# First-turn low halves of h moved to the vector engine; scalar and vector order of the prologue and the turn body rearranged

A Trainium2 kernel in raw Bass, reviewed for correctness before it was run.

## The reference

~~~python
import numpy as np
import jax
import jax.numpy as jnp
def _softmax(x, axis=-1):
    return jax.nn.softmax(x, axis=axis)
def _gelu(x):
    return jax.nn.gelu(x, approximate=True)
def _silu(x):
    return jax.nn.silu(x)
def _sigmoid(x):
    return jax.nn.sigmoid(x)
def _layernorm(x, axis=-1, eps=1e-05):
    m = jnp.mean(x, axis=axis, keepdims=True)
    v = jnp.var(x, axis=axis, keepdims=True)
    return (x - m) / jnp.sqrt(v + eps)
def _scatter_add(tgt, idx, src, axis=0):
    return tgt.at[idx].add(src)
def _segment_sum(src, seg, n):
    return jax.ops.segment_sum(src, seg, n)
kernel_name = 'mk_adj_preln_d2_adj_r2_e7982d'
def setup_inputs(seed: int=0):
    np.random.seed(seed)
    _w = jnp.asarray
    def _rec_inputs():
        import jax
        import jax.numpy as jnp
        _gk = jax.random.key(seed)
        x = -0.0001538 + 1 * jax.random.normal(jax.random.fold_in(_gk, 1), (128, 64, 384), jnp.float32)
        _a = jax.random.bernoulli(jax.random.fold_in(_gk, 2), 0.0625, (128, 64, 64))
        adj = _a.astype(jnp.int32)
        return (x, adj)
    x, adj = _rec_inputs()
    def _L0_gnn_setup():
        import jax, jax.numpy as jnp
        import numpy as np
        D = 384
        NEG = -1000000000.0
        key = jax.random.key(seed)
        ks = jax.random.split(key, 12)
        B, N = (8, 512)
        x = jax.random.normal(ks[0], (B, N, D), dtype=jnp.float32)
        section_mask_full = jax.random.randint(ks[1], (B, N, N), 0, 2, dtype=jnp.int32)
        sentence_mask_full = jax.random.randint(ks[2], (B, N, N), 0, 2, dtype=jnp.int32)
        s = 1.0 / np.sqrt(D)
        W1 = jax.random.normal(ks[3], (D, D), dtype=jnp.float32) * s
        b1 = jnp.zeros((D,), dtype=jnp.float32)
        W2 = jax.random.normal(ks[4], (D, D), dtype=jnp.float32) * s
        b2 = jnp.zeros((D,), dtype=jnp.float32)
        W3 = jax.random.normal(ks[5], (D, D), dtype=jnp.float32) * s
        b3 = jnp.zeros((D,), dtype=jnp.float32)
        W4 = jax.random.normal(ks[6], (D, D), dtype=jnp.float32) * s
        b4 = jnp.zeros((D,), dtype=jnp.float32)
        return {'x': x, 'section_mask_full': section_mask_full, 'sentence_mask_full': sentence_mask_full, 'W1': W1, 'b1': b1, 'W2': W2, 'b2': b2, 'W3': W3, 'b3': b3, 'W4': W4, 'b4': b4}
    _L0_gnn_all = _L0_gnn_setup()
    _L0_gnn_in = {k: v for k, v in _L0_gnn_all.items() if k in ('W1', 'b1', 'W2', 'b2', 'W3', 'b3', 'W4', 'b4')}
    del _L0_gnn_all
    def _L1_gnn_setup():
        import jax, jax.numpy as jnp
        import numpy as np
        B, L, H = (8, 128, 384)
        R = 128
        NUM_REL = 80
        NUM_BASE = NUM_REL // 2
        key = jax.random.key(seed)
        ks = jax.random.split(key, 12)
        s = 0.02
        E = jax.random.normal(ks[3], (NUM_REL, R), jnp.float32) * s
        E = E.at[0].set(0.0)
        return {'hidden_states': jax.random.normal(ks[0], (B, L, H), jnp.float32), 'heads': jax.random.randint(ks[1], (B, L, L), 0, 2), 'rels': jax.random.randint(ks[2], (B, L, L), 0, NUM_BASE), 'E': E, 'Wadj': jax.random.normal(ks[4], (H, H), jnp.float32) * s, 'badj': jnp.zeros((H,), jnp.float32), 'Wrev': jax.random.normal(ks[5], (H, H), jnp.float32) * s, 'brev': jnp.zeros((H,), jnp.float32), 'Wself': jax.random.normal(ks[6], (H, H), jnp.float32) * s, 'bself': jnp.zeros((H,), jnp.float32), 'Wr': jax.random.normal(ks[7], (H, R), jnp.float32) * s, 'br': jnp.zeros((H,), jnp.float32), 'Wrr': jax.random.normal(ks[8], (H, R), jnp.float32) * s, 'brr': jnp.zeros((H,), jnp.float32)}
    _L1_gnn_all = _L1_gnn_setup()
    _L1_gnn_in = {k: v for k, v in _L1_gnn_all.items() if k in ('E', 'Wadj', 'badj', 'Wrev', 'brev', 'Wself', 'bself', 'Wr', 'br', 'Wrr', 'brr')}
    del _L1_gnn_all
    return {'x': x, 'adj': adj, 'L0_gnn_W1': _L0_gnn_in['W1'], 'L0_gnn_b1': _L0_gnn_in['b1'], 'L0_gnn_W2': _L0_gnn_in['W2'], 'L0_gnn_b2': _L0_gnn_in['b2'], 'L0_gnn_W3': _L0_gnn_in['W3'], 'L0_gnn_b3': _L0_gnn_in['b3'], 'L0_gnn_W4': _L0_gnn_in['W4'], 'L0_gnn_b4': _L0_gnn_in['b4'], 'L1_gnn_E': _L1_gnn_in['E'], 'L1_gnn_Wadj': _L1_gnn_in['Wadj'], 'L1_gnn_badj': _L1_gnn_in['badj'], 'L1_gnn_Wrev': _L1_gnn_in['Wrev'], 'L1_gnn_brev': _L1_gnn_in['brev'], 'L1_gnn_Wself': _L1_gnn_in['Wself'], 'L1_gnn_bself': _L1_gnn_in['bself'], 'L1_gnn_Wr': _L1_gnn_in['Wr'], 'L1_gnn_br': _L1_gnn_in['br'], 'L1_gnn_Wrr': _L1_gnn_in['Wrr'], 'L1_gnn_brr': _L1_gnn_in['brr']}
def reference(x, adj, L0_gnn_W1, L0_gnn_b1, L0_gnn_W2, L0_gnn_b2, L0_gnn_W3, L0_gnn_b3, L0_gnn_W4, L0_gnn_b4, L1_gnn_E, L1_gnn_Wadj, L1_gnn_badj, L1_gnn_Wrev, L1_gnn_brev, L1_gnn_Wself, L1_gnn_bself, L1_gnn_Wr, L1_gnn_br, L1_gnn_Wrr, L1_gnn_brr):
    import jax
    import jax.numpy as jnp
    def _L0_gnn_ref(x, section_mask_full, sentence_mask_full, W1, b1, W2, b2, W3, b3, W4, b4):
        import jax, jax.numpy as jnp
        import numpy as np
        D = 384
        NEG = -1000000000.0
        sec = section_mask_full.astype(x.dtype)
        sen = sentence_mask_full.astype(x.dtype)
        mask0 = section_mask_full == 0
        mask1 = section_mask_full == 1
        q = x @ W1.T + b1
        k = x @ W2.T + b2
        att = jnp.einsum('bnd,bmd->bnm', q, k) / 28.0
        dia_att = jax.nn.softmax(jnp.where(mask0, NEG, att), axis=2)
        prior_att = jax.nn.softmax(jnp.where(mask0, NEG, 2.0 * sec + 4.0 * sen), axis=2)
        fusion_att = jax.nn.softmax(jnp.where(mask0, NEG, dia_att * prior_att), axis=2)
        g_x1 = jnp.einsum('bnm,bmd->bnd', fusion_att, x) @ W3.T + b3
        no_self_att = jax.nn.softmax(jnp.where(mask1, NEG, att), axis=2)
        g_x2 = jnp.einsum('bnm,bmd->bnd', no_self_att, g_x1) @ W4.T + b4
        return g_x1 + g_x2
    def _L1_gnn_ref(hidden_states, heads, rels, E, Wadj, badj, Wrev, brev, Wself, bself, Wr, br, Wrr, brr):
        import jax, jax.numpy as jnp
        import numpy as np
        B, L, H = (8, 128, 384)
        R = 128
        NUM_REL = 80
        NUM_BASE = NUM_REL // 2
        hs = hidden_states
        adj = heads.astype(hs.dtype)
        radj = jnp.swapaxes(adj, 1, 2)
        deg = adj.sum(-1)
        rdeg = radj.sum(-1)
        deg_c = jnp.where(deg > 0, deg, 1.0)
        rdeg_c = jnp.where(rdeg > 0, rdeg, 1.0)
        ctx = jnp.matmul(adj, hs @ Wadj.T + badj) / deg_c[..., None]
        ctx = ctx + jnp.matmul(radj, hs @ Wrev.T + brev) / rdeg_c[..., None]
        ctx = ctx + hs @ Wself.T + bself
        agg = jnp.einsum('bij,bijr->bir', adj, E[rels])
        rel = agg @ Wr.T + br * deg[..., None]
        rr = jnp.swapaxes(rels, 1, 2) + NUM_BASE
        rr = jnp.where(rr > NUM_BASE, rr, 0)
        ragg = jnp.einsum('bij,bijr->bir', radj, E[rr])
        rel = rel + ragg @ Wrr.T + brr * rdeg[..., None]
        return ctx + rel
    h = jnp.maximum(_layernorm(x, axis=-1), 0.0)
    x = x + _L0_gnn_ref(h, adj, adj, L0_gnn_W1, L0_gnn_b1, L0_gnn_W2, L0_gnn_b2, L0_gnn_W3, L0_gnn_b3, L0_gnn_W4, L0_gnn_b4)
    h = jnp.maximum(_layernorm(x, axis=-1), 0.0)
    x = x + _L1_gnn_ref(h, adj, adj, L1_gnn_E, L1_gnn_Wadj, L1_gnn_badj, L1_gnn_Wrev, L1_gnn_brev, L1_gnn_Wself, L1_gnn_bself, L1_gnn_Wr, L1_gnn_br, L1_gnn_Wrr, L1_gnn_brr)
    return x
_drawn_inputs = setup_inputs
def setup_inputs(seed=0):
    import zlib
    import numpy as np
    out = dict(_drawn_inputs(seed))
    spreads = {'L0_gnn_b1': (0.0, 0.8),
     'L0_gnn_b2': (0.0, 0.8),
     'L0_gnn_b3': (0.0, 0.1),
     'L0_gnn_b4': (0.0, 0.1),
     'L1_gnn_badj': (0.0, 0.1),
     'L1_gnn_brev': (0.0, 0.1),
     'L1_gnn_bself': (0.0, 0.1),
     'L1_gnn_br': (0.0, 0.1),
     'L1_gnn_brr': (0.0, 0.1)}
    factors = {'L0_gnn_W1': 5.242,
     'L0_gnn_W2': 5.11,
     'L1_gnn_E': 2.862,
     'L1_gnn_Wr': 4.793,
     'L1_gnn_Wrr': 4.059}
    for name, (base, spread) in spreads.items():
        noise = np.random.default_rng([zlib.crc32(name.encode()), seed]).standard_normal(out[name].shape)
        drawn = base * np.exp(spread * noise) if base else spread * noise
        out[name] = jnp.asarray(drawn.astype(out[name].dtype))
    for name, factor in factors.items():
        out[name] = (out[name] * factor).astype(out[name].dtype)
    return out
~~~

## The kernel before

This version passed the check below.

Parts that the change does not touch are left out, as marked.

~~~python
from contextlib import ExitStack
import concourse.bass as bass
from concourse import mybir
F32 = mybir.dt.float32
F32R = mybir.dt.float32r
F16 = mybir.dt.float16
I32 = mybir.dt.int32
ALU = mybir.AluOpType
ACT = mybir.ActivationFunctionType
AX = mybir.AxisListType
P = 128
GRAPHS, N, D = 128, 64, 384
TILES = 4
W = TILES * P
ST = GRAPHS * N // W
C = D // P
R = 128
REL, REL_REV = 1, 41
EPS = 1e-5
H_SCALE = 64.0
F_SCALE = 1024.0
ATT_SCALE = 1.0 / (28.0 * H_SCALE * H_SCALE)
BIG = 1e9 / ATT_SCALE
LO = 32
J_YZ = 0
J_T = (6, 7, 13)
J_X1 = (8, 9, 11, 12)
J_ADJT = 10
J_ATT = 13
J_AGG = (14, 15, 16, 20, 21, 22)
J_H2T = 17
J_SELF, J_ADJ, J_REV = (25, 26, 29, 34), (23, 27, 30, 35), (24, 28, 31, 39)
J_FT, J_AT = 32, 33
J_HT = 36
N_SELF, N_ADJ, N_REV = (3, 4, 7, 10), (1, 5, 8, 11), (2, 6, 9, 12)
class Turn:
    def __init__(self, it, u):
        self.it, self.u = it, u
    def plus(self, n):
        return Turn(self.it, self.u + n)
    @property
    def par(self):
# ... lines 43 to 48 left out
    def dma(self, per, k):
        return (self.it + self.u // 2) * (16 * per) + 16 * k
def wait(eng, sem, value):
    if isinstance(value, int) and value <= 0:
        return
    eng.wait_ge(sem, value)
def build(nc, x, adj, w0, b0, E, w1, b1, Wr, br, Wrr, brr, out):
# ... lines 56 to 60 left out
    with ExitStack() as ctx:
        def sb(name, shape, dt=F32):
            return ctx.enter_context(nc.sbuf_tensor(name, shape, dt))
        def sem(name):
            return ctx.enter_context(nc.semaphore(name))
        bank = [ctx.enter_context(nc.psum_tensor(f"bank{i}", [P, 512], F32)) for i in range(8)]
        def ps(job, n=512):
            return bank[job % 8][:, 0:n]
        names = ("G", "W34T", "W3T", "WadjT", "WrevT", "WselfT")
        w_hi = {k: sb(k + "_hi", [P, C, D], F32R) for k in names}
        w_lo = {k: sb(k + "_lo", [P, C, D], F32R) for k in names}
# ... lines 72 to 89 left out
        h = sb("h", [P, TILES, D])
        h_parts = sb("h_parts", [P, 2, TILES, 2, D], F16)
        h2_parts = sb("h2_parts", [P, TILES, 2, D], F16)
        hT = sb("hT", [P, C, W])
# ... lines 94 to 131 left out
        AT = sb("AT", [P, TILES, P])
# ... lines 133 to 147 left out
        c_in, r_in = sem("c_in"), sem("r_in")
        ident_ready, consts_ready, zeros_ready = sem("ident_ready"), sem("consts_ready"), sem("zeros_ready")
        prep_dve, prep_full, prep_hi, prep_lo = sem("prep_dve"), sem("prep_full"), sem("prep_hi"), sem("prep_lo")
        yz_full = sem("yz_full")
        hT_full = sem("hT_full")
        t_full = sem("t_full")
        x1_full = sem("x1_full")
        adjT_full = sem("adjT_full")
        drow_full = sem("drow_full")
        att_full = sem("att_full")
        h2T_full = sem("h2T_full")
        agg_full = sem("agg_full")
        out_full = sem("out_full")
        fT_full = sem("fT_full")
        aT_full = sem("aT_full")
        af_full = sem("af_full")
        s_yz_hi = sem("s_yz_hi")
        s_hT_hi = sem("s_hT_hi")
        s_tT = sem("s_tT")
        s_h2 = sem("s_h2")
        s_h2_hi = sem("s_h2_hi")
        s_adjT = sem("s_adjT")
        s_drow = sem("s_drow")
        s_h2T_hi = sem("s_h2T_hi")
        s_agg_hi = sem("s_agg_hi")
        s_sc = sem("s_sc")
        s_exp = sem("s_exp")
        s_zexp = sem("s_zexp")
        s_h = sem("s_h")
        s_h_hi = sem("s_h_hi")
        s_h_lo = sem("s_h_lo")
        s_fT_hi = sem("s_fT_hi")
        s_AT = sem("s_AT")
        s_af_hi = sem("s_af_hi")
        v_yz_lo = sem("v_yz_lo")
        v_hT_lo = sem("v_hT_lo")
        v_x1 = sem("v_x1")
        v_st = sem("v_st")
        v_mv = sem("v_mv")
        v_ve = sem("v_ve")
        v_nmr = sem("v_nmr")
        v_h2_lo = sem("v_h2_lo")
        v_h2T_lo = sem("v_h2T_lo")
        v_agg_lo = sem("v_agg_lo")
        v_adj = sem("v_adj")
        v_dcol = sem("v_dcol")
        v_a = sem("v_a")
        v_f = sem("v_f")
        v_An = sem("v_An")
        v_Fn = sem("v_Fn")
        v_st0 = sem("v_st0")
        v_mv0 = sem("v_mv0")
        v_ve0 = sem("v_ve0")
        v_nmr0 = sem("v_nmr0")
        v_fT_lo = sem("v_fT_lo")
        v_af_lo = sem("v_af_lo")
        v_out_step = sem("v_out_step")
        v_out = sem("v_out")
        g_xb = sem("g_xb")
        g_rstd = sem("g_rstd")
        g_rstd0 = sem("g_rstd0")
        g_h_lo = sem("g_h_lo")
        g_hT = sem("g_hT")
        FULL = {"G": 1, "W4T": 4, "b1W2": 7, "bias": 8, "W34T": 9, "W3T": 12, "WrT": 15, "WrrT": 16,
                "WadjT": 17, "WrevT": 20, "rows": 23, "WselfT": 24}
        PREP_BANK = {"G": (0, 1, 2), "W4T": (3, 6, 7), "b1W2": (4,), "bias": (4,), "W34T": (0, 1, 3),
                     "W3T": (2, 5, 6), "WrT": (7,), "WrrT": (4,), "WadjT": (0, 1, 3), "rows": (5,),
                     "WrevT": (2, 6, 7), "WselfT": (3, 4, 5)}
        def prep_bank(name, c=0, n=D):
            return bank[PREP_BANK[name][c]][:, 0:n]
        block = ctx.enter_context(nc.Block())
        def turns(eng, body, last):
            body(Turn(0, 0))
            body(Turn(0, 1))
            with eng.Fori(1, ST // 2 - 1) as it:
                body(Turn(it, 0))
                body(Turn(it, 1))
            body(Turn(ST // 2 - 1, 0))
            last(Turn(ST // 2 - 1, 1))
        def graph(g):
            return slice(g * N, (g + 1) * N)
        def is_last(t, ahead):
            return isinstance(t.it, int) and t.index + ahead >= ST
        @block.sync
        def _(sp):
# ... lines 233 to 240 left out
            for c in range(C):
                for to, w in ((W1n, W1), (W2n, W2)):
                    sp.dma_start(to[:, c], w[c * P:(c + 1) * P]).then_inc(w12_in[c], 16)
            load(Turn(0, 0))
            sp.dma_start(W4n, natural(W4)).then_inc(w_in["W4"], 16)
            for k in range(2):
# ... lines 247 to 252 left out
            sp.dma_start(W3n[:], natural(W3)).then_inc(w_in["W3"], 16)
            load_adj(Turn(0, 0))
            load_adj(Turn(0, 1))
            for k, w in enumerate((Wr, Wrr)):
                sp.dma_start(WrN[:, k], w.rearrange("(c p) r -> p c r", p=P)).then_inc(r_in, 16)
# ... lines 258 to 263 left out
            sp.wait_ge(prep_full, FULL["W4T"] + 2)
            load(Turn(0, 1))
            sp.wait_ge(prep_full, FULL["b1W2"])
            sp.dma_start(W2n, natural(Wrev)).then_inc(w_in["Wrev"], 16)
            sp.wait_ge(prep_full, FULL["W3T"] + 2)
            sp.dma_start(W3n[:], natural(Wself)).then_inc(w_in["Wself"], 16)
            def turn(t):
                if not is_last(t, 2):
                    sp.wait_ge(g_xb, t.count(4, 4))
                    load(t.plus(2))
                    sp.wait_ge(v_adj, t.count(10, 1))
                    load_adj(t.plus(2))
                for i in range(TILES):
                    wait(sp, v_out, t.count(4, i + 1))
                    sp.dma_start(out_v[t.index][:, i], x1[:, t.par, i]).then_inc(out_sent[t.par], 16)
            turns(sp, turn, turn)
            for par in range(2):
                sp.wait_ge(out_sent[par], 16 * TILES * ST // 2)
        @block.gpsimd
        def _(pool):
            nc.gpsimd.memset(id32[:], 0.0).then_inc(zeros_ready, 1)
            nc.gpsimd.memset(id16[:], 0.0).then_inc(zeros_ready, 1)
            pool.wait_ge(zeros_ready, 2)
            for m in (id32, id16):
                nc.gpsimd.affine_select(out=m[:], in_=m[:], compare_op=ALU.not_equal, fill=1.0, base=0,
                                        pattern=[[-1, P]], channel_multiplier=1).then_inc(ident_ready, 1)
            nc.gpsimd.memset(minus_half[:], -0.5).then_inc(consts_ready, 1)
            nc.gpsimd.memset(relL[:], 0.0).then_inc(consts_ready, 1)
            nc.gpsimd.memset(rows_b[:], 0.0).then_inc(consts_ready, 1)
            nc.gpsimd.memset(An[:], 0.0).then_inc(consts_ready, 1)
            nc.gpsimd.memset(dcol[:], 0.0).then_inc(consts_ready, 1)
            pool.wait_ge(consts_ready, 5)
            nc.gpsimd.memset(dcol[:, :, 0:2, 4], 1.0).then_inc(consts_ready, 1)
            def rstd_of(t, ready, signal, ln, part):
                pool.wait_ge(*ready)
                nc.gpsimd.tensor_tensor(rstd[:, ln, part], ve[:, ln, part], minus_half[:, part],
                                        ALU.pow).then_inc(signal, 1)
            def norm0(t):
                wait(pool, s_h_hi, t.count(2, 0))
                rstd_of(t, (v_ve0, t.count(1, 1)), g_rstd0, 0, slice(0, TILES))
            def low_h(t):
                pool.wait_ge(s_h_hi, t.count(2, 2))
                pool.wait_ge(hT_full, t.count(3, 3))
                for g in range(2):
                    nc.gpsimd.tensor_tensor(h[graph(g)], h[graph(g)], h_parts[graph(g), t.par, :, g],
                                            ALU.subtract).then_inc(g_h_lo, 1)
                    pool.wait_ge(g_h_lo, t.count(2, g + 1))
            def add_bias(t):
                wait(pool, out_sent[t.par], t.dma(4, 0))
                pool.wait_ge(x_in[t.par], t.dma(1, 1))
                for i in range(TILES):
                    nc.gpsimd.tensor_tensor(x1[:, t.par, i], xin[:, t.par, i], bias0[:], ALU.add).then_inc(g_xb, 1)
            def join_hT(t):
                for c in range(C):
                    pool.wait_ge(v_hT_lo, t.count(3, c + 1))
                    wait(pool, att_full, t.count(1, 0))
                    nc.gpsimd.tensor_tensor(hT[:, c], hT_hi[:, c].bitcast(F32), hT_lo[:, c].bitcast(F32),
                                            ALU.add).then_inc(g_hT, 1)
            def turn(t):
                if not is_last(t, 1):
                    low_h(t.plus(1))
                    join_hT(t.plus(1))
                for i in range(TILES):
                    rstd_of(t, (v_ve, t.count(4, i + 1)), g_rstd, 1, slice(i, i + 1))
                if not is_last(t, 2):
                    norm0(t.plus(2))
                if not is_last(t, 1):
                    add_bias(t.plus(1))
            pool.wait_ge(consts_ready, 1)
            norm0(Turn(0, 0))
            join_hT(Turn(0, 0))
            norm0(Turn(0, 1))
            low_h(Turn(0, 0))
            pool.wait_ge(prep_full, FULL["rows"])
            pool.wait_ge(prep_dve, 9)
            add_bias(Turn(0, 0))
            turns(pool, turn, turn)
        @block.scalar
        def _(act):
            def norm0(t):
                act.wait_ge(x_in[t.par], t.dma(1, 1))
                act.wait_ge(v_nmr0, t.count(1, 1))
                wait(act, v_h2_lo, t.count(8, -8))
                wait(act, s_h_lo, t.count(2, 0))
                for i in range(TILES):
                    nc.scalar.activation(h[:, i], xin[:, t.par, i], ACT.Relu, bias=nmr[:, 0, i:i + 1],
                                         scale=rstd[:, 0, i:i + 1]).then_inc(s_h, 1)
            def high_h(t, g):
                act.wait_ge(s_h, t.count(4, 4))
                nc.scalar.activation(h_parts[graph(g), t.par, :, g], h[graph(g)], ACT.Copy).then_inc(s_h_hi, 1)
            def place_low_h(t):
                act.wait_ge(g_h_lo, t.count(2, 2))
                for g in range(2):
                    nc.scalar.activation(h_parts[graph(1 - g), t.par, :, g], h[graph(g)], ACT.Copy).then_inc(s_h_lo, 1)
            def copy_hT(t):
                for c in range(C):
                    act.wait_ge(hT_full, t.count(3, c + 1))
                    nc.scalar.activation(hT_hi[:, c], ps(J_HT + c), ACT.Copy).then_inc(s_hT_hi, 1)
            def copy_tT(t, c):
                act.wait_ge(t_full, t.count(3, c + 1))
                nc.scalar.activation(tT[:, c], ps(J_T[c]), ACT.Identity,
                                     bias=tb[:, c:c + 1]).then_inc(s_tT, 1)
            def copy_adjT(t):
                act.wait_ge(v_dcol, t.count(11, 1))
                nc.scalar.activation(adj_b[:, t.par, :, 0:P],
                                     bank[J_ADJT % 8][:].bitcast(F16)[:, 0:W].rearrange("p (t i) -> p t i", t=TILES),
                                     ACT.Copy).then_inc(s_adjT, 1)
            def copy_drow(t):
                act.wait_ge(drow_full, t.count(1, 1))
                nc.scalar.activation(drow[:, t.par], bank[J_ADJT % 8][0:64].bitcast(F16)[:, W:2 * W],
                                     ACT.Copy).then_inc(s_drow, 1)
            def norm1(t, i):
                act.wait_ge(v_nmr, t.count(4, i + 1))
                if i == 0 and not is_last(t, 1):
                    wait(act, s_h_lo, t.plus(1).count(2, 2))
                nc.scalar.activation(h[:, i], x1[:, t.par, i], ACT.Relu, bias=nmr[:, 1, i:i + 1],
                                     scale=rstd[:, 1, i:i + 1]).then_inc(s_h2, 1)
                act.wait_ge(s_h2, t.count(4, i + 1))
                for g in range(2):
                    nc.scalar.activation(h2_parts[graph(g), i, g], h[graph(g), i], ACT.Copy).then_inc(s_h2_hi, 1)
            def copy_scores(t):
                act.wait_ge(att_full, t.count(1, 1))
                for g in range(2):
                    r = slice(g * N, (g + 1) * N)
                    last = nc.scalar.activation(sc[r], bank[J_ATT % 8][r].rearrange("p (t j) -> p t j", t=TILES)[:, :, r],
                                                ACT.Copy)
                last.then_inc(s_sc, 1)
            def exp_scores(t):
                act.wait_ge(v_a, t.count(3, 3))
                nc.scalar.activation(e[:], a[:], ACT.Exp, scale=ATT_SCALE).then_inc(s_exp, 1)
            def exp_fusion(t):
                act.wait_ge(v_f, t.count(8, 5))
                nc.scalar.activation(zx[:], z[:], ACT.Exp).then_inc(s_zexp, 1)
            def copy_fT(t):
                act.wait_ge(fT_full, t.count(1, 1))
                nc.scalar.activation(fa_hi[:, :, 0:P], ps(J_FT).rearrange("p (t i) -> p t i", t=TILES),
                                     ACT.Copy, scale=F_SCALE).then_inc(s_fT_hi, 1)
                act.wait_ge(aT_full, t.count(1, 1))
                nc.scalar.activation(AT[:], ps(J_AT).rearrange("p (t i) -> p t i", t=TILES),
                                     ACT.Copy).then_inc(s_AT, 1)
            def copy_af(t):
                act.wait_ge(af_full, t.count(1, 1))
                nc.scalar.activation(fa_hi[:, :, P:2 * P], ps(J_AT).rearrange("p (t i) -> p t i", t=TILES),
                                     ACT.Copy, scale=F_SCALE).then_inc(s_af_hi, 1)
            def pair(job):
                return bank[job % 8][:].rearrange("p (t i) -> p t i", t=2)
            def turn(t):
                n = t.plus(1)
                more = not is_last(t, 1)
                for k in range(2 * C):
                    act.wait_ge(yz_full, t.count(6, k + 1))
                    nc.scalar.activation(yz_hi[:, k // 2, 2 * (k % 2):2 * (k % 2) + 2], pair(J_YZ + k), ACT.Copy,
                                         scale=1.0 / (H_SCALE * F_SCALE)).then_inc(s_yz_hi, 1)
                if more:
                    copy_tT(n, 0)
                    copy_tT(n, 1)
                    place_low_h(n)
                norm1(t, 0)
                norm1(t, 1)
                if more:
                    copy_adjT(n)
                if more:
                    copy_tT(n, 2)
                norm1(t, 2)
                if more:
                    copy_drow(n)
                norm1(t, 3)
                def copy_agg(k):
                    act.wait_ge(agg_full, t.count(6, k + 1))
                    nc.scalar.activation(yz_hi[:, k % C, 2 * (k // C):2 * (k // C) + 2], pair(J_AGG[k]),
                                         ACT.Copy).then_inc(s_agg_hi, 1)
                if more:
                    copy_scores(n)
                for k in range(C):
                    copy_agg(k)
                for c in range(C):
                    act.wait_ge(h2T_full, t.count(3, c + 1))
                    nc.scalar.activation(hT_hi[:, c], ps(J_H2T + c), ACT.Copy).then_inc(s_h2T_hi, 1)
                for k in range(C, 2 * C):
                    copy_agg(k)
                more2 = not is_last(t, 2)
                if more2:
                    norm0(t.plus(2))
                if more:
                    exp_scores(n)
                if more2:
                    high_h(t.plus(2), 0)
                if more:
                    exp_fusion(n)
                if more2:
                    high_h(t.plus(2), 1)
                if more:
                    copy_fT(n)
                    copy_af(n)
                if not is_last(t, 2):
                    copy_hT(t.plus(2))
            def copy_weight(name, chunks=range(C)):
                for c in chunks:
                    act.wait_ge(prep_full, FULL[name] + c)
                    nc.scalar.activation(w_hi[name][:, c], prep_bank(name, c), ACT.Copy).then_inc(prep_hi, 1)
            first = Turn(0, 0)
            copy_weight("G")
            norm0(first)
            copy_hT(first)
            high_h(first, 0)
            high_h(first, 1)
            act.wait_ge(prep_dve, 4)
            for c in range(C):
                copy_tT(first, c)
            copy_adjT(first)
            copy_scores(first)
            copy_drow(first)
            copy_weight("W34T", (0,))
            exp_scores(first)
            copy_weight("W34T", (1,))
            exp_fusion(first)
            copy_weight("W34T", (2,))
            copy_weight("W3T")
            place_low_h(first)
            norm0(Turn(0, 1))
            high_h(Turn(0, 1), 0)
            high_h(Turn(0, 1), 1)
            copy_weight("WadjT")
            copy_weight("WrevT")
            copy_fT(first)
            copy_weight("WselfT")
            copy_af(first)
            copy_hT(Turn(0, 1))
            turns(act, turn, turn)
        @block.vector
        def _(dve):
            def norm0_stats(t):
                dve.wait_ge(x_in[t.par], t.dma(1, 1))
                for i in range(TILES):
                    nc.vector.bn_stats(st6[:, 0, i], xin[:, t.par, i]).then_inc(v_st0, 1)
                dve.wait_ge(v_st0, t.count(4, 4))
                nc.vector.memset(spacer[:], 0.0)
                for i in range(TILES):
                    nc.vector.bn_aggr(mv[:, 0, i], st6[:, 0, i]).then_inc(v_mv0, 1)
                dve.wait_ge(v_mv0, t.count(4, 4))
                wait(dve, g_rstd0, t.count(1, 0))
                nc.vector.tensor_scalar(ve[:, 0], mv[:, 0, :, 1], EPS, H_SCALE ** -2, ALU.add,
                                        ALU.mult).then_inc(v_ve0, 1)
            def norm0_shift(t):
                dve.wait_ge(g_rstd0, t.count(1, 1))
                wait(dve, s_h, t.count(4, 0))
                nc.vector.scalar_tensor_tensor(out=nmr[:, 0], in0=mv[:, 0, :, 0], scalar=-1.0, in1=rstd[:, 0],
                                               op0=ALU.mult, op1=ALU.mult).then_inc(v_nmr0, 1)
            def split_hT(t, c):
                dve.wait_ge(s_hT_hi, t.count(3, c + 1))
                nc.vector.tensor_tensor(hT_lo[:, c], ps(J_HT + c), hT_hi[:, c].bitcast(F32),
                                        ALU.subtract).then_inc(v_hT_lo, 1)
            def masks(t):
                adj_f = mask[:, 0:TILES]
# ... lines 518 to 522 left out
                for g in range(2):
                    for to in range(2):
                        nc.vector.tensor_copy(adj_b[graph(to), t.par, :, P + g * N:P + (g + 1) * N],
                                              mask[graph(g), 0:TILES]).then_inc(v_adj, 1)
                nc.vector.tensor_scalar(mask[:, TILES:], adj_f, -1.0, 1.0, ALU.mult, ALU.add).then_inc(v_adj, 1)
                nc.vector.tensor_scalar(neg[:, 0:TILES], adj_f, -1.0, BIG, ALU.add, ALU.mult).then_inc(v_adj, 1)
                nc.vector.tensor_scalar(neg[:, TILES:], adj_f, -BIG, None, ALU.mult).then_inc(v_adj, 1)
                nc.vector.tensor_reduce(deg[:, 0], adj_f, AX.X, ALU.add).then_inc(v_adj, 1)
            def degrees(t):
# ... lines 532 to 536 left out
                for g in range(2):
                    last = nc.vector.tensor_reduce(deg[graph(g), 1], adjT[graph(g), :, g], AX.X, ALU.add)
                last.then_inc(v_dcol, 1)
                done(1)
# ... lines 541 to 573 left out
            def split_h2(t, i, graphs=range(2)):
                for g in graphs:
                    dve.wait_ge(s_h2_hi, t.count(8, 2 * i + g + 1))
                    nc.vector.tensor_tensor(h2_parts[graph(1 - g), i, g], h[graph(g), i], h2_parts[graph(g), i, g],
                                            ALU.subtract).then_inc(v_h2_lo, 1)
            def shift_scores(t):
                dve.wait_ge(s_sc, t.count(1, 1))
# ... lines 581 to 588 left out
                nc.vector.tensor_tensor(a[:], a[:], amax[:].unsqueeze(2).broadcast_to([P, 2 * TILES, N]),
                                        ALU.subtract).then_inc(v_a, 1)
            def weights(t):
                dve.wait_ge(s_exp, t.count(1, 1))
# ... lines 593 to 619 left out
            def split_fa(t, job, hi_ready, part, signal):
                dve.wait_ge(hi_ready, t.count(1, 1))
                nc.vector.scalar_tensor_tensor(out=fa_lo[:, :, part], in0=ps(job).rearrange("p (t i) -> p t i", t=TILES),
                                               scalar=F_SCALE, in1=fa_hi[:, :, part], op0=ALU.mult,
                                               op1=ALU.subtract).then_inc(signal, 1)
            def result(t, i):
                result_self(t, i)
# ... lines 627 to 645 left out
            def split_yz(t, k):
                dve.wait_ge(s_yz_hi, t.count(6, k + 1))
                part = slice(2 * (k % 2), 2 * (k % 2) + 2)
                nc.vector.scalar_tensor_tensor(out=yz_lo[:, k // 2, part],
                                               in0=bank[(J_YZ + k) % 8][:].rearrange("p (t i) -> p t i", t=2),
                                               scalar=1.0 / (H_SCALE * F_SCALE), in1=yz_hi[:, k // 2, part].bitcast(F32),
                                               op0=ALU.mult, op1=ALU.subtract).then_inc(v_yz_lo, 1)
            def split_agg(t, k):
                dve.wait_ge(s_agg_hi, t.count(6, k + 1))
                part = slice(2 * (k // C), 2 * (k // C) + 2)
                nc.vector.tensor_tensor(yz_lo[:, k % C, part], bank[J_AGG[k] % 8][:].rearrange("p (t i) -> p t i", t=2),
                                        yz_hi[:, k % C, part].bitcast(F32), ALU.subtract).then_inc(v_agg_lo, 1)
            def split_h2T(t, c):
                dve.wait_ge(s_h2T_hi, t.count(3, c + 1))
                nc.vector.tensor_tensor(hT_lo[:, c], ps(J_H2T + c), hT_hi[:, c].bitcast(F32),
                                        ALU.subtract).then_inc(v_h2T_lo, 1)
            def turn(t):
                n, m = t.plus(1), t.plus(2)
                more, more2 = not is_last(t, 1), not is_last(t, 2)
                for k in range(2 * C):
                    split_yz(t, k)
                if more:
                    masks(n)
                if more2:
                    norm0_stats(m)
                residual0(t, 0)
                norm1_shift(t, 0)
                residual0(t, 1)
                split_h2(t, 0, (0,))
                norm1_shift(t, 1)
                split_h2(t, 0, (1,))
                residual0(t, 2)
                split_h2(t, 1, (0,))
                norm1_shift(t, 2)
                split_h2(t, 1, (1,))
                if more:
                    degrees(n)
                residual0(t, 3)
                split_h2(t, 2, (0,))
                norm1_shift(t, 3)
                split_h2(t, 2, (1,))
                split_h2(t, 3)
                for k in range(C):
                    split_agg(t, k)
                for c in range(C):
                    split_h2T(t, c)
                if more2:
                    norm0_shift(m)
                for k in range(C, 2 * C):
                    split_agg(t, k)
                if more:
                    edge_rows(n)
                    shift_scores(n)
                result_self(t, 0)
                if more:
                    weights(n)
                result_adj(t, 0)
                if more:
                    off_edge_weights(n)
                result_rev(t, 0)
                if more:
                    fusion(n)
                result(t, 1)
                result(t, 2)
                if more:
                    split_fa(n, J_FT, s_fT_hi, slice(0, P), v_fT_lo)
                result_self(t, 3)
                result_adj(t, 3)
                if more:
                    split_fa(n, J_AT, s_af_hi, slice(P, 2 * P), v_af_lo)
                if more2:
                    split_hT(m, 0)
                result_rev(t, 3)
                if more2:
                    split_hT(m, 1)
                    split_hT(m, 2)
            def split_weight(name, chunks=range(C)):
                for c in chunks:
                    dve.wait_ge(prep_hi, names.index(name) * C + c + 1)
                    nc.vector.tensor_tensor(w_lo[name][:, c], prep_bank(name, c), w_hi[name][:, c].bitcast(F32),
                                            ALU.subtract).then_inc(prep_lo, 1)
            first = Turn(0, 0)
            norm0_stats(first)
            norm0_shift(first)
            split_weight("G")
            for c in range(C):
                dve.wait_ge(prep_full, FULL["W4T"] + c)
                nc.vector.tensor_copy(W4T[:, c], prep_bank("W4T", c)).then_inc(prep_dve, 1)
            dve.wait_ge(prep_full, FULL["b1W2"])
            nc.vector.tensor_scalar(tb[:], prep_bank("b1W2", n=C), H_SCALE, None, ALU.mult).then_inc(prep_dve, 1)
            for c in range(C):
                split_hT(first, c)
            masks(first)
            dve.wait_ge(c_in, 16 * 6)
            dve.wait_ge(consts_ready, 6)
            nc.vector.tensor_copy(b3m[:], b3c[:].unsqueeze(2).broadcast_to([P, C, P])).then_inc(prep_dve, 1)
            for k in range(2):
                nc.vector.tensor_copy(relL[:, k, k:k + LO + 1:LO],
                                      relE[:, k:k + 1].broadcast_to([P, 2])).then_inc(prep_dve, 1)
            nc.vector.tensor_tensor(bias0[:], bias0[:], b4bc[:], ALU.add).then_inc(prep_dve, 1)
            norm0_stats(Turn(0, 1))
            norm0_shift(Turn(0, 1))
            degrees(first)
            edge_rows(first)
            dve.wait_ge(prep_full, FULL["bias"])
            dve.wait_ge(prep_dve, 8)
            nc.vector.tensor_tensor(bias0[:], prep_bank("bias"), bias0[:], ALU.add).then_inc(prep_dve, 1)
            shift_scores(first)
            split_weight("W34T", (0,))
            weights(first)
            off_edge_weights(first)
            split_weight("W34T", (1,))
            fusion(first)
            split_weight("W34T", (2,))
            split_weight("W3T")
            for k, w in enumerate(("WrT", "WrrT")):
                dve.wait_ge(prep_full, FULL[w])
                nc.vector.tensor_copy(WrTs[:, k], prep_bank(w)).then_inc(prep_dve, 1)
            split_weight("WadjT")
            dve.wait_ge(r_in, 16 * 12)
            dve.wait_ge(prep_full, FULL["rows"])
            nc.vector.tensor_tensor(rows[:], prep_bank("rows")[0:64], rows_b[:], ALU.add).then_inc(prep_dve, 1)
            split_weight("WrevT")
# ... lines 769 to 771 left out
            for c in range(C):
                split_hT(Turn(0, 1), c)
            dve.wait_ge(prep_dve, 12)
            nc.vector.tensor_scalar(rows[:], rows[:], H_SCALE, None, ALU.mult).then_inc(prep_dve, 1)
# ... lines 776 to 779 left out
            nc.vector.tensor_tensor(rank[LO:64], rows[LO:64], rows_r[LO:64].bitcast(F32),
                                    ALU.subtract).then_inc(prep_dve, 1)
            turns(dve, turn, turn)
        @block.tensor
        def _(pe):
# ... lines 785 to 845 left out
                group(ps(J_SELF[i], D), sum(g, [(drow[:, t.par, chunk(i)], rank[:])])).then_inc(out_full, 1)
            def neighbours_job(i, job, part, w):
                g = [three(yz_hi[:, c, i, part], yz_lo[:, c, i, part], w_hi[w][:, c], w_lo[w][:, c]) for c in range(C)]
                group(ps(job, D), sum(g, [])).then_inc(out_full, 1)
            def adj_job(i):
                neighbours_job(i, J_ADJ[i], slice(0, P), "WadjT")
            def rev_job(i):
                neighbours_job(i, J_REV[i], slice(P, 2 * P), "WrevT")
            def yz_job(t, k):
                for half in range(2):
                    i, c = 2 * (k % 2) + half, k // 2
                    to, hi, lo = (v.rearrange("p (m t) -> p m t", m=2) for v in (
                        ps(J_YZ + k)[:, half * 2 * P:(half + 1) * 2 * P], fa_hi[:, i], fa_lo[:, i]))
                    for g in range(2):
                        parts = h_parts[:, t.par, i, g, chunk(c)]
                        last = group(to[:, :, graph(g)], [(parts, hi[:, :, graph(g)]), (parts, lo[:, :, graph(g)])])
                last.then_inc(yz_full, 1)
            def agg_job(t, k):
                for half in range(2):
                    i, c = 2 * (k // C) + half, k % C
                    to, adjs = (v.rearrange("p (m t) -> p m t", m=2) for v in (
                        ps(J_AGG[k])[:, half * 2 * P:(half + 1) * 2 * P], adj_b[:, t.par, i]))
                    for g in range(2):
                        last = group(to[:, :, graph(g)], [(h2_parts[:, i, g, chunk(c)], adjs[:, :, graph(g)])])
                last.then_inc(agg_full, 1)
            def turn(t):
                n, m = t.plus(1), t.plus(2)
                more, more2 = not is_last(t, 1), not is_last(t, 2)
                pe.wait_ge(v_fT_lo, t.count(1, 1))
                pe.wait_ge(v_af_lo, t.count(1, 1))
                pe.wait_ge(s_h_lo, t.count(2, 2))
                for k in range(2 * C):
                    if k == 2:
                        wait(pe, v_out, t.count(4, 0))
                    if k >= 4 and more:
                        pe.wait_ge(v_hT_lo, n.count(3, k - 3))
                    yz_job(t, k)
                if more:
                    t_job(n, 0)
                    t_job(n, 1)
                pe.wait_ge(v_yz_lo, t.count(6, 6))
                x1_job(t, 0)
                x1_job(t, 1)
                if more:
                    adjT_job(n)
                x1_job(t, 2)
                x1_job(t, 3)
                if more:
                    t_job(n, 2)
                    drow_job(n)
                pe.wait_ge(s_adjT, t.count(1, 1))
                pe.wait_ge(v_adj, t.count(10, 6))
                pe.wait_ge(v_h2_lo, t.count(8, 4))
                for k in range(C):
                    agg_job(t, k)
                if more:
                    att_job(n)
                if more:
                    pe.wait_ge(s_drow, n.count(1, 1))
                pe.wait_ge(v_x1, t.count(4, 3))
                for i in range(TILES):
# ... lines 907 to 912 left out
                for k in range(C, 2 * C):
                    if k == 4 and more:
                        pe.wait_ge(s_sc, n.count(1, 1))
                    if k == 5:
# ... lines 917 to 933 left out
                rev_job(2)
                if more:
                    fT_job(n)
                pe.wait_ge(v_out, t.count(4, 2))
                self_job(t, 3)
                adj_job(3)
                if more:
                    af_job(n)
                pe.wait_ge(v_out, t.count(4, 3))
# ... lines 943 to 950 left out
            def W34_job(c):
                group(prep_bank("W34T", c), [(W3n[:, o, chunk(c)], W4T[:, o]) for o in range(C)]).then_inc(prep_full, 1)
            first = Turn(0, 0)
            for o in range(C):
                pe.wait_ge(w12_in[o], 32)
# ... lines 956 to 991 left out
            pe.wait_ge(prep_lo, 6)
            transposed("WadjT", W1n)
            pe.wait_ge(w_in["Wrev"], 16)
            pe.wait_ge(prep_lo, 9)
# ... lines 996 to 1004 left out
            pe.wait_ge(prep_lo, 18)
            hT_job(Turn(0, 1))
            turns(pe, turn, turn)
INPUTS = ("x", "adj", "L0_gnn_W1", "L0_gnn_b1", "L0_gnn_W2", "L0_gnn_b2", "L0_gnn_W3", "L0_gnn_b3", "L0_gnn_W4",
          "L0_gnn_b4", "L1_gnn_E", "L1_gnn_Wadj", "L1_gnn_badj", "L1_gnn_Wrev", "L1_gnn_brev", "L1_gnn_Wself",
          "L1_gnn_bself", "L1_gnn_Wr", "L1_gnn_br", "L1_gnn_Wrr", "L1_gnn_brr")
def kernel(**inputs):
# ... lines 1012 to 1016 left out
    for name in INPUTS:
        v = np.ascontiguousarray(inputs[name])
        arrays[f"in_{name}"] = v
        d[name] = nc.dram_tensor(f"in_{name}", v.shape, mybir.dt.from_np(v.dtype), kind="ExternalInput").ap()
    out = nc.dram_tensor("out", (GRAPHS, N, D), F32, kind="ExternalOutput").ap()
# ... lines 1022 to 1029 left out
~~~

## The change

The prologue should stop waiting on the chain from GpSimd to ScalarE that forms and places the fp16 low parts of the first turn's `h`. VectorE now subtracts and writes them straight into `h_parts`, so `h` is released sooner and ScalarE can normalise turn 1 before it copies the adjacency. Inside a turn, ScalarE runs `norm1(t, 2)` ahead of the copies for the next turn, and the first aggregate is evacuated and split before tile 3 is finished. The placement semaphore is renamed `h_lo_placed` because two engines now signal it, and the `g_h_lo` waits move down by one turn.

~~~diff
--- before.py
+++ after.py
@@ -174,9 +174,9 @@
         s_exp = sem("s_exp")
         s_zexp = sem("s_zexp")
         s_h = sem("s_h")
         s_h_hi = sem("s_h_hi")
-        s_h_lo = sem("s_h_lo")
+        h_lo_placed = sem("h_lo_placed")
         s_fT_hi = sem("s_fT_hi")
         s_AT = sem("s_AT")
         s_af_hi = sem("s_af_hi")
         v_yz_lo = sem("v_yz_lo")
@@ -306,9 +306,9 @@
                 pool.wait_ge(hT_full, t.count(3, 3))
                 for g in range(2):
                     nc.gpsimd.tensor_tensor(h[graph(g)], h[graph(g)], h_parts[graph(g), t.par, :, g],
                                             ALU.subtract).then_inc(g_h_lo, 1)
-                    pool.wait_ge(g_h_lo, t.count(2, g + 1))
+                    pool.wait_ge(g_h_lo, t.count(2, g - 1))
             def add_bias(t):
                 wait(pool, out_sent[t.par], t.dma(4, 0))
                 pool.wait_ge(x_in[t.par], t.dma(1, 1))
                 for i in range(TILES):
@@ -332,9 +332,8 @@
             pool.wait_ge(consts_ready, 1)
             norm0(Turn(0, 0))
             join_hT(Turn(0, 0))
             norm0(Turn(0, 1))
-            low_h(Turn(0, 0))
             pool.wait_ge(prep_full, FULL["rows"])
             pool.wait_ge(prep_dve, 9)
             add_bias(Turn(0, 0))
             turns(pool, turn, turn)
@@ -343,19 +342,19 @@
             def norm0(t):
                 act.wait_ge(x_in[t.par], t.dma(1, 1))
                 act.wait_ge(v_nmr0, t.count(1, 1))
                 wait(act, v_h2_lo, t.count(8, -8))
-                wait(act, s_h_lo, t.count(2, 0))
+                wait(act, h_lo_placed, t.count(2, 0))
                 for i in range(TILES):
                     nc.scalar.activation(h[:, i], xin[:, t.par, i], ACT.Relu, bias=nmr[:, 0, i:i + 1],
                                          scale=rstd[:, 0, i:i + 1]).then_inc(s_h, 1)
             def high_h(t, g):
                 act.wait_ge(s_h, t.count(4, 4))
                 nc.scalar.activation(h_parts[graph(g), t.par, :, g], h[graph(g)], ACT.Copy).then_inc(s_h_hi, 1)
             def place_low_h(t):
-                act.wait_ge(g_h_lo, t.count(2, 2))
+                act.wait_ge(g_h_lo, t.count(2, 0))
                 for g in range(2):
-                    nc.scalar.activation(h_parts[graph(1 - g), t.par, :, g], h[graph(g)], ACT.Copy).then_inc(s_h_lo, 1)
+                    nc.scalar.activation(h_parts[graph(1 - g), t.par, :, g], h[graph(g)], ACT.Copy).then_inc(h_lo_placed, 1)
             def copy_hT(t):
                 for c in range(C):
                     act.wait_ge(hT_full, t.count(3, c + 1))
                     nc.scalar.activation(hT_hi[:, c], ps(J_HT + c), ACT.Copy).then_inc(s_hT_hi, 1)
@@ -374,9 +373,9 @@
                                      ACT.Copy).then_inc(s_drow, 1)
             def norm1(t, i):
                 act.wait_ge(v_nmr, t.count(4, i + 1))
                 if i == 0 and not is_last(t, 1):
-                    wait(act, s_h_lo, t.plus(1).count(2, 2))
+                    wait(act, h_lo_placed, t.plus(1).count(2, 2))
                 nc.scalar.activation(h[:, i], x1[:, t.par, i], ACT.Relu, bias=nmr[:, 1, i:i + 1],
                                      scale=rstd[:, 1, i:i + 1]).then_inc(s_h2, 1)
                 act.wait_ge(s_h2, t.count(4, i + 1))
                 for g in range(2):
@@ -419,24 +418,23 @@
                     copy_tT(n, 1)
                     place_low_h(n)
                 norm1(t, 0)
                 norm1(t, 1)
+                norm1(t, 2)
                 if more:
                     copy_adjT(n)
-                if more:
                     copy_tT(n, 2)
-                norm1(t, 2)
-                if more:
                     copy_drow(n)
-                norm1(t, 3)
                 def copy_agg(k):
                     act.wait_ge(agg_full, t.count(6, k + 1))
                     nc.scalar.activation(yz_hi[:, k % C, 2 * (k // C):2 * (k // C) + 2], pair(J_AGG[k]),
                                          ACT.Copy).then_inc(s_agg_hi, 1)
+                copy_agg(0)
+                norm1(t, 3)
+                copy_agg(1)
                 if more:
                     copy_scores(n)
-                for k in range(C):
-                    copy_agg(k)
+                copy_agg(2)
                 for c in range(C):
                     act.wait_ge(h2T_full, t.count(3, c + 1))
                     nc.scalar.activation(hT_hi[:, c], ps(J_H2T + c), ACT.Copy).then_inc(s_h2T_hi, 1)
                 for k in range(C, 2 * C):
@@ -469,8 +467,9 @@
             high_h(first, 1)
             act.wait_ge(prep_dve, 4)
             for c in range(C):
                 copy_tT(first, c)
+            norm0(Turn(0, 1))
             copy_adjT(first)
             copy_scores(first)
             copy_drow(first)
             copy_weight("W34T", (0,))
@@ -478,13 +477,11 @@
             copy_weight("W34T", (1,))
             exp_fusion(first)
             copy_weight("W34T", (2,))
             copy_weight("W3T")
-            place_low_h(first)
-            norm0(Turn(0, 1))
+            copy_weight("WadjT")
             high_h(Turn(0, 1), 0)
             high_h(Turn(0, 1), 1)
-            copy_weight("WadjT")
             copy_weight("WrevT")
             copy_fT(first)
             copy_weight("WselfT")
             copy_af(first)
@@ -683,11 +680,12 @@
                 residual0(t, 3)
                 split_h2(t, 2, (0,))
                 norm1_shift(t, 3)
                 split_h2(t, 2, (1,))
+                split_agg(t, 0)
                 split_h2(t, 3)
-                for k in range(C):
-                    split_agg(t, k)
+                split_agg(t, 1)
+                split_agg(t, 2)
                 for c in range(C):
                     split_h2T(t, c)
                 if more2:
                     norm0_shift(m)
@@ -734,8 +732,12 @@
             dve.wait_ge(prep_full, FULL["b1W2"])
             nc.vector.tensor_scalar(tb[:], prep_bank("b1W2", n=C), H_SCALE, None, ALU.mult).then_inc(prep_dve, 1)
             for c in range(C):
                 split_hT(first, c)
+            for g in range(2):
+                dve.wait_ge(s_h_hi, g + 1)
+                nc.vector.tensor_tensor(h_parts[graph(1 - g), 0, :, g], h[graph(g)], h_parts[graph(g), 0, :, g],
+                                        ALU.subtract).then_inc(h_lo_placed, 1)
             masks(first)
             dve.wait_ge(c_in, 16 * 6)
             dve.wait_ge(consts_ready, 6)
             nc.vector.tensor_copy(b3m[:], b3c[:].unsqueeze(2).broadcast_to([P, C, P])).then_inc(prep_dve, 1)
@@ -872,9 +874,9 @@
                 n, m = t.plus(1), t.plus(2)
                 more, more2 = not is_last(t, 1), not is_last(t, 2)
                 pe.wait_ge(v_fT_lo, t.count(1, 1))
                 pe.wait_ge(v_af_lo, t.count(1, 1))
-                pe.wait_ge(s_h_lo, t.count(2, 2))
+                pe.wait_ge(h_lo_placed, t.count(2, 2))
                 for k in range(2 * C):
                     if k == 2:
                         wait(pe, v_out, t.count(4, 0))
                     if k >= 4 and more:
~~~

## The check

The check is the build for the chip, then a run in the instruction-level simulator with its race detector on. The run must end, and the outputs must be finite and agree with the reference within bounds. The ways it can end:

A. it passes
B. a data race: two accesses to the same memory (SBUF, PSUM or DRAM) that nothing orders, a PSUM bank conflict among them
C. a semaphore race: a wait that different increments can meet, or an increment or clear that is not ordered with a wait and can change what the wait sees
D. deadlock or hang: instructions wait on each other for ever, whether the build finds the cycle, the simulator stops, or the run times out
E. NaN or inf turns up in an output or on the way
F. wrong values: finite, but they differ from the reference by more than the check allows
G. a read of memory that was never written or still holds another tile's data, or an access out of bounds
H. the build refuses the kernel: no space, an operand or instruction that the hardware rules do not allow, or a check of the builder such as low-precision accumulation
I. the chip stops the program with an error

## The review, before the run

The listing leaves some lines out. Waits inside them are taken as unchanged from the passing version.

**`g_h_lo` counts.** GpSimd no longer runs `low_h(Turn(0, 0))`, so after part g of turn T the total is 2(T-1)+g+1 = 2T+g-1. That is exactly `t.count(2, g - 1)`: 1 and 2 for T=1, 3 and 4 for T=2. `place_low_h` waits for `t.count(2, 0)` = 2T, which is both parts. `low_h` is only called with `t.plus(1)`, so no value is zero or negative.

**`h_lo_placed`, two incrementing engines.** VectorE adds 2 for turn 0 and ScalarE adds 2 for each later turn, so the total after turn T is 2T+2. This matches the waits in PE's turn and in `norm1`. ScalarE's first increment follows its own `wait(act, h_lo_placed, t.count(2, 0))` = 2 in `norm0(Turn(0, 1))`, and only VectorE can meet that. The increments are therefore ordered. PE's turn-0 wait for 2 comes before `place_low_h` of turn 1, which sits behind `yz_full` >= 6.

**`h` overwritten earlier.** `norm0(Turn(0, 1))` now writes `h` before `copy_adjT(first)`. The turn-0 readers are:
- PE's transposes: ScalarE itself waited for `hT_full` 3 in `copy_hT(first)`.
- `high_h`: VectorE waits for `s_h_hi` 1 and 2 before it signals.
- VectorE's new subtract: covered by `h_lo_placed` >= 2.

The new subtract leaves `h` unchanged, so dropping the `hT_full` wait there is harmless. GpSimd's in-place write for turn 1 waits for `s_h_hi` 4, which transitively follows VectorE's read.

**New VectorE write.** It fills `h_parts[graph(1 - g), 0, :, g]`, the same region as `place_low_h`, shape [64, 4, 384]. Both inputs start on the same partition, and the form matches `split_h2`. There is one rounding to fp16 from an fp32 difference, as before. Turn 2's ScalarE write to these bytes follows `h_lo_placed` >= 2.

**Prologue deadlock.** ScalarE now blocks on `v_nmr0` >= 2 after `copy_tT`. The old next step, `copy_adjT(first)`, waited for `v_dcol`, which VectorE raises later than `norm0_shift(Turn(0, 1))`, so the wait adds no new dependency. The load of turn 1 needs `prep_full` 6, and `prep_dve` >= 4 already implies 7. The weight copies keep their order, so the `prep_hi` indices hold.

**Lost transitive order on GpSimd.** Reloading `xin[:, 0]` relies on `add_bias(first)` following ScalarE's read. `norm0(Turn(0, 1))` on GpSimd still waits for `s_h_hi` 2.

**Turn body, progress.** `copy_agg(0)` needs `agg_job(t, 0)`, which reads `h2_parts` tiles 0 and 1 behind `v_h2_lo` >= 8t+4. VectorE reaches that before `degrees(n)`. `drow_job(n)` could not depend on anything after `split_h2(t, 2, (1,))` in the old order, since `copy_drow` stood before `norm1(t, 3)`. The new `split_agg(t, 0)` sits at the same point. `norm1(t, 3)` needs `norm1_shift(t, 3)`, which precedes `split_agg(t, 0)`. No cycle appears, and the last turn simply drops the `n` work.

**Turn body, memory.** `copy_agg(0)` writes `yz_hi[:, 0, 0:2]`. PE's `x1_job` reads finish before `agg_full`, and `split_yz` reads finish before `v_yz_lo` 6, which PE waits for.

**PSUM banks.** The first aggregates use banks 6, 7 and 0. Banks 6 and 7 held `t_job(n, 0)` and `t_job(n, 1)`, whose copies precede `norm1(t, 1)` and so precede `v_h2_lo` 8t+4. Bank 0 was freed by `residual0(t, 0)`. Bank 5 is guarded by `s_sc` at `k == 4`, so moving `copy_scores` after two aggregates matters to nobody. Bank 2 is guarded by `s_drow` before the h2 transposes.

**Least trusted place:** `h_lo_placed`, shared by two engines, followed by the early overwrite of `h`. Both close by the waits above.

Chances: A 90, B 3, C 2, D 2, E 0.5, F 1, G 0.5, H 1, I 0.
Forecast: A

## The result

The version passed the check.

## Why

The check passed, and no variant with a part removed is shown. The pass is evidence for the whole version. The reasons below come from the printed lines, and every slip named is not run.

**`g_h_lo` with two increments fewer.** `low_h(Turn(0, 0))` is gone, so turn 1 brings the first increments.
- After part g of turn T the total is 2T+g-1, which is what `pool.wait_ge(g_h_lo, t.count(2, g - 1))` asks. For T=1 that is 1 and 2.
- `act.wait_ge(g_h_lo, t.count(2, 0))` asks for 2T, which means both parts of turn T are done.
- Slip: with the old `g + 1`, GpSimd would wait for 3 right after its first increment. The next one stands behind that wait, so it would hang.

**`h` overwritten by turn 1 before the adjacency copy.** ScalarE's `norm0(Turn(0, 1))` rewrites `h`. Three readers of turn 0 must be done:
- PE's transposes, by `act.wait_ge(hT_full, t.count(3, c + 1))` in `copy_hT(first)`.
- ScalarE's own `high_h`, because VectorE waits with `dve.wait_ge(s_h_hi, g + 1)` before it signals.
- VectorE's new subtract, by `wait(act, h_lo_placed, t.count(2, 0))`, which is 2 for turn 1.

The wait for `v_nmr0` at 2 in the same `norm0` backs this up: its second increment comes from VectorE's `norm0_shift(Turn(0, 1))`, which stands after both subtracts. So a smaller count on `h_lo_placed` here cannot be called a data race from these lines alone.

**`h_lo_placed` signalled by two engines.** VectorE gives increments 1 and 2. ScalarE's first comes after its own wait for 2, so only VectorE can meet that wait. PE's turn 0 waits for 2, and ScalarE's first increment stands behind `yz_full` of that turn.

**Prologue progress.** On VectorE the new wait for `s_h_hi` precedes `masks(first)`. On ScalarE both `high_h(first, ...)` precede `act.wait_ge(prep_dve, 4)` and follow `copy_hT(first)`, whose work VectorE has already awaited in `split_hT`. The later `v_nmr0` wait comes from VectorE's `norm0_shift(Turn(0, 1))`, which stands before `degrees(first)`.

Slip: with `norm0(Turn(0, 1))` before `high_h(first, 0)`, ScalarE would wait for `v_nmr0`, which VectorE raises after the subtracts, and then for `h_lo_placed`, while VectorE waited for an `s_h_hi` that ScalarE raises further down.

**Turn progress.** VectorE's `split_agg(t, 0)` waits for ScalarE's `copy_agg(0)`, which stands after `copy_adjT(n)` and `copy_drow(n)`. VectorE has passed `degrees(n)` and the first four `v_h2_lo` of the turn by then.

Slip: suppose `split_agg(t, 0)` stood before `degrees(n)` on VectorE. It would wait for ScalarE, and ScalarE would wait in `copy_adjT(n)` for `v_dcol`, raised by the later `degrees(n)`.

**`yz_hi`, `yz_lo` and banks.** The early copy still follows `agg_full`, and PE issues `agg_job` after the `x1_job` calls. Aggregates 0 to 2 use banks 6, 7 and 0, and the scores use bank 5.

**Numbers.** The old path subtracted in fp32 and then rounded to fp16 in a copy. The new one subtracts and rounds on write. The Trainium skill, "VectorE: DVE Perf Modes", gives VectorE fp32 internal compute.

**Not settled.** `count`, `drow_job`, `x1_job`, `residual0` and part of PE's turn are among the lines left out. Their behaviour is inferred from their use and from the earlier pass. No timing is shown, so a gain in speed is not established.

## On a chip

No chip run is shown, so timing and the fp16 rounding on the device stay open. The Trainium skill, "VectorE: DVE Perf Modes", describes a hang for a VectorE instruction whose two SBUF tensor inputs start in different quadrants; by the code, the new subtract reads both inputs from `graph(g)`, so it is not such an instruction.

## The review in hindsight

The forecast A was right. The deciding step was the count over `h_lo_placed` together with the list of turn-0 readers of `h`: "ScalarE's first increment follows its own `wait(act, h_lo_placed, t.count(2, 0))` = 2". It closes the shared semaphore and the early overwrite at once. The argument that `split_agg(t, 0)` could not meet a later `drow_job` dependency was also sound, because it used the order of the passing version to bound lines that are left out.

There is one real gap. The paragraph on prologue deadlock traces ScalarE's new wait on `v_nmr0` but not VectorE's new wait, `dve.wait_ge(s_h_hi, g + 1)`, as a possible link in a cycle. The printed order closes it: both `high_h(first, ...)` calls come before ScalarE's `act.wait_ge(prep_dve, 4)`, and VectorE has raised those four before it reaches the subtract.

## What to carry to other kernels

When the first turn's share of a signal moves to another engine, recount every wait on both semaphores: the one that loses increments and the one that now has two sources. A semaphore with two signalling engines holds here because the second engine waits for the first one's full count before it adds its own. When a buffer is refilled earlier, list every reader of the old contents and find the wait that covers each. For every wait that is moved or added, follow the signalling engine's code up to the increment and check that nothing on the way needs the waiter's later code.
